# A change to a kernel

A Trainium2 kernel in raw Bass. Each change is traced through the code before it is run; then its result is given, and at the end why.

## The inputs

The reference program's inputs, by name, type and shape:

~~~text
x: float32 [4, 256, 256]
ctx_1024: float32 [4, 256, 128]
L0_attn_q_kernel: float32 [256, 2048]
L0_attn_k_kernel: float32 [256, 512]
L0_attn_v_kernel: float32 [256, 512]
L0_attn_out_kernel: float32 [2048, 256]
L0_xattn_Wq: float32 [128, 128]
L0_xattn_bq: float32 [128]
L0_xattn_Wk: float32 [128, 128]
L0_xattn_bk: float32 [128]
L0_ffn_shared_w1: float32 [2, 256, 176]
L0_ffn_shared_b1: float32 [2, 176]
L0_ffn_shared_w2: float32 [2, 176, 256]
L0_ffn_shared_b2: float32 [2, 256]
L0_ffn_routed_w1: float32 [16, 256, 176]
L0_ffn_routed_b1: float32 [16, 176]
L0_ffn_routed_w2: float32 [16, 176, 256]
L0_ffn_routed_b2: float32 [16, 256]
L0_ffn_centroids: float32 [16, 256]
L0_ffn_bias: float32 [16]
~~~

## The kernel

This version passes the check below. Parts that the changes do not touch are left out, as marked.

~~~python
from contextlib import ExitStack
import itertools
import numpy as np
import concourse.bass as bass
from concourse import mybir
F32 = mybir.dt.float32
F32R = mybir.dt.float32r
ALU = mybir.AluOpType
ACT = mybir.ActivationFunctionType
AX = mybir.AxisListType
P = 128
B, T, C = 4, 256, 256
KC = C // P
TT = T // P
NT = B * TT
H, HK, D = 16, 4, 128
G = H // HK
W = 128
SCALE = float(1.0 / np.sqrt(D))
MASKED = -1e30
CX = 128
CROSS = 2 * D + 64
NS, NR, KR, FF = 2, 16, 4, 176
NE = NS + NR
F = NE * FF
NC = -(-F // P)
LAST = F - (NC - 1) * P
UNGATED = NS * FF // P
TOP = NC - 1
UP_COLS = LAST + NR
DOWN_ROWS = LAST + NR + NS
NI = 2 * NC
AFTER = 3
EPS = 1e-5
THETA = 10000.0
N = B * T
HALF = 512
NEVER = -3e38
FAR = 3e38
I32 = mybir.dt.int32
RSQRT_BITS = 0x5F3759DF
NEWTON = 3
NEWTON_STEPS = 2 + 3 * NEWTON
SLOT_AT = {"q0": -1.25, "k0": -1, "q1": -0.75, "q2": -0.5, "q3": 1.75,
           "k1": 2.75, "q4": 4.75, "v1": 5.5, "v0": 6.5, "q5": 7.25, "q6": 7.75, "q7": 11,
           "n": 25.5, "m0": 26.5, "m1": 26.75, "y": 29.35}
WINDOW = -2.5
def in_window(at):
    w = int((at - WINDOW) // H)
    return w, at - H * w
SLOTS = sorted(SLOT_AT, key=lambda s: in_window(SLOT_AT[s])[1])
NSLOT = len(SLOTS)
LATE = [s for s in SLOTS if in_window(SLOT_AT[s])[0] == 1]
FILLS = [(turn, s) for turn in range(B + 1) for s in SLOTS if (turn if s in LATE else turn < B)]
ROPES = [s for s in SLOTS if s[0] in "kq"]
NROPE = len(ROPES)
SPLITS = [s for s in SLOTS if s[0] == "v"]
NSPLIT = len(SPLITS)
LAST_M = [s for s in SLOTS if s[0] == "m"][-1]
LAST_V = [s for s in SLOTS if s[0] == "v"][-1]
RING = 2
AHEAD = RING
WORK_AT = {
    "pe": {"score": 0, "slot": 0, "turn": 3, "values0": 7.25, "values1": 9, "out0": 9.25,
           "out1": 11},
    "act": {"next x": 11.6, "slot": 0, "exp": 0.74, "probs_hi": 3, "heads_hi0": 7.25, "heads_hi1": 9.25,
            "normed 1": 25.2, "normed 2": 28.95},
    "dve": {"slot": 0, "top": -0.5, "recip": 0.74, "probs_lo": 3, "heads_lo0": 7.25, "heads_lo1": 9,
            "residual": 22.75, "moments 1": 23, "moments 2": 26.75},
    "pool": {"next x": 11.7, "slot": 0, "normalise": 0.5, "norm 1": 22.75, "norm 2": 26.75, "keep": 28.75},
}
LATER = {"act": {"y": -0.05}, "dve": {"n": -0.5, "m0": -0.75, "m1": -0.25, "y": -0.25}}
PIECE_NAMES = ["q0", "k", "q1", "q2", "v", "q3", "o0", "o1", "o2", "o3"]
PIECE_AT = dict(zip(PIECE_NAMES, (-2.1, -2.05, -2.0, 2.2, 2.3, 5.4, 6.6, 8.1, 10.1, 12.1)))
ONCE_AT = {
    "pe": {"cross 0": -2.6, "cross 1": -2.4, "energy 0": -2.3, "energy 1": -2.25,
# ... lines 77 to 80 left out
            "e_top 2": 2.6, "e_rsum 2": 3.3, "e_top 3": 3.55, "e_rsum 3": 4.3},
    "pool": {"x": -2.45, "e_norm 0": -0.85, "e_norm 1": 0.6, "e_norm 2": 3.3, "e_norm 3": 4.4},
}
def window_order(engine):
    events = []
    for work, lag in WORK_AT[engine].items():
        if work == "slot":
            events += [(SLOT_AT[s] + lag + LATER.get(engine, {}).get(s, 0), work, s) for s in SLOTS if engine != "pool" or s in ROPES]
        elif work in ("residual", "keep") or " " in work:
            events.append((lag, work, 0))
        elif work[-1] in "01":
            events += [(G * g + lag, work, g) for g in range(HK)]
        else:
            events += [(h + lag, work, h) for h in range(H)]
    turns = [(in_window(at)[1], in_window(at)[0], work, of) for at, work, of in events]
    assert all(window in (0, 1) for _, window, _, _ in turns), engine
    turns += [(at, "once", name, 0) for name, at in ONCE_AT[engine].items()]
    if engine in ("act", "dve"):
        turns += [(PIECE_AT[name], "once", "piece", PIECE_NAMES.index(name)) for name in PIECE_NAMES]
    return [(window, work, of) for _, window, work, of in sorted(turns, key=lambda e: e[0])]
def take_turn(engine, b, windows, doers):
    for window, work, of in window_order(engine):
        if window not in windows:
            continue
        if window == "once":
            doers["once"](work, of)
        else:
            doers[work](b - window, of)
def slot_count(b, s):
    turn = b + (s in LATE)
    if isinstance(turn, int):
        return FILLS.index((turn, s)) + 1
    return NSLOT * turn - len(LATE) + SLOTS.index(s) + 1
def freed_count(b, s):
    turn, n = b + (s in LATE), SLOTS.index(s)
    if isinstance(turn, int):
        before = [i for i, (_, other) in enumerate(FILLS[:slot_count(b, s) - 1]) if (n - SLOTS.index(other)) % 2 == 0]
        return before[-1] + 1 if before else 0
    return NSLOT * turn - len(LATE) + n - 1
def rope_count(b, s):
    return NROPE * b + ROPES.index(s) + 1
def split_count(b, s):
    return NSPLIT * b + SPLITS.index(s) + 1
def head_count(b, h):
    return H * b + h + 1 + AHEAD
def place(engine, name):
    return ORDER[engine].index(name) + 1
def pv_count(b, g, blk):
    return 2 * HK * b + 2 * g + blk + 2
def half_of(i):
    return divmod(i, NC)
def rows_of(i):
    return LAST if i % NC == TOP else P
def up_cols(c):
    return UP_COLS if c == TOP else P
def down_rows(c):
    return DOWN_ROWS if c == TOP else P
def is_top(i):
    return i % NC == TOP
def nth_up(i):
    return i - i // NC
def step_of(u):
    return u + u // (NC - 1)
NU = 2 * (NC - 1)
def split_place(c):
    return 1 if c == TOP else c + 2
def gate_count(i):
    h, c = half_of(i)
    return h * (NC - UNGATED) + c - UNGATED + 1
def gate_parts(i):
    c = i % NC
    parts, row, end = [], max(c * P, NS * FF), c * P + rows_of(i)
    while row < end:
        expert = row // FF
        stop = min(end, (expert + 1) * FF)
        parts.append((expert - NS, row - c * P, stop - c * P))
        row = stop
    return parts
def down_count(i):
    return i + 1 - (i >= NC)
NORM_TILES = ((0, 4), (4, 6), (6, 7), (7, 8))
NORM_ORDER = [("stats", 0), ("var", 0), ("shift", 0), ("stats", 1), ("var", 1), ("stats", 2), ("shift", 1),
              ("var", 2), ("stats", 3), ("var", 3), ("shift", 2), ("shift", 3)]
STORED_BY_ACT = 6
BY_DVE = (0, 1, 7)
BY_ACT = (2, 3, 4, 5, 6)
def final_count(work, g):
    count = 0
    for w, n in NORM_ORDER:
        a, z = NORM_TILES[n]
        count += {"stats": z - a, "var": z - a, "shift": 2 if n < len(NORM_TILES) - 1 else 1}[w]
        if (w, n) == (work, g):
            return count
def gates_loaded(i):
    return 16 * sum(len(gate_parts(j)) for j in range(i % 3, i + 1, 3) if j % NC >= UNGATED)
def rope_tables():
    fraction = np.arange(0, D, 2, dtype=np.float32) / np.float32(D)
    timescale = np.float32(THETA) ** fraction
    angle = np.arange(T, dtype=np.float32)[:, None] / timescale[None, :]
    cos, sin = np.cos(angle).T, np.sin(angle).T
    cos_t = np.concatenate([cos, cos], 0)
    sin_t = np.concatenate([-sin, sin], 0)
    return cos_t, sin_t
def window_mask():
    p, j = np.arange(W)[:, None], np.arange(2 * W)[None, :]
    return np.where((j >= p) & (j <= p + W), np.float32(0), np.float32(MASKED)).astype(np.float32)
def decoder_layer(nc, x, xt, cross_0, cross_1, pieces, w1, w2, small, tables_c, ident_c, out, gates_d):
    es = ExitStack()
    with es:
        def sb(name, shape, dt=F32, where=es):
            return where.enter_context(nc.sbuf_tensor(name, shape, dt))
        def sem(name):
            return es.enter_context(nc.semaphore(name))
        bank = [es.enter_context(nc.psum_tensor(f"bank{i}", [P, HALF], F32)) for i in range(8)]
# ... lines 195 to 202 left out
        bn = sb("bn", [P, TT, 6])
        var_eps = sb("var_eps", [P, TT])
        negated = sb("negated", [P, 2, TT])
        newton = sb("newton", [P, 3, TT])
        factor = sb("factor", [P, TT])
        unused = sb("unused", [P, 1])
        small_sb = sb("small_sb", [P, NC + NR])
        b1_cols, gbias_sb = small_sb[:, 0:NC], small_sb[:, NC:NC + NR]
        ntop = sb("ntop", [P, 2, 2])
        psums = sb("psums", [P, RING, 2])
        rsums = sb("rsums", [P, RING, 2])
        ln_stats = sb("ln_stats", [P, NT, 6])
        ln_mv = sb("ln_mv", [P, NT, 2])
# ... lines 216 to 219 left out
        HT = NT // 2
        SC = NR + 4
# ... lines 222 to 229 left out
        att = ExitStack()
        to_256 = sb("to_256", [P, 24])
        stage = sb("stage", [P, 4, 1024], F32, att)
# ... lines 233 to 239 left out
        xT_hi = sb("xT_hi", [P, KC, T], F32R, att)
        xT_lo = sb("xT_lo", [P, KC, T], F32R, att)
        tables = sb("tables", [P, 2 * HALF], F32, att)
        cos_t, sin_t, mask = tables[:, 0:T], tables[:, T:2 * T], tables[:, 2 * T:2 * T + 2 * W]
        swapped = sb("swapped", [P, 2, HALF], F32, att)
        by_cos = sb("by_cos", [P, 2, HALF], F32, att)
        by_sin = sb("by_sin", [P, 2, HALF], F32, att)
        queryT = sb("queryT", [P, 4, 2, T], F32, att)
        keyT = sb("keyT", [P, HK, T], F32, att)
        scores = sb("scores", [P, 2, 3 * W], F32, att)
        probs = sb("probs", [P, RING, 3 * W], F32, att)
        nprobs = sb("nprobs", [P, RING, 3 * W], F32, att)
        v_hi = sb("v_hi", [P, TT, HK * D], F32R, att)
# ... lines 253 to 267 left out
        cross.close()
        wo_hi = sb("wo_hi", [P, H, C], F32R, att)
        wo_lo = sb("wo_lo", [P, H, C], F32R, att)
        att.close()
        x2T_hi = sb("x2T_hi", [P, KC, N], F32R)
        x2T_lo = sb("x2T_lo", [P, KC, N], F32R)
        raw = ExitStack()
        w1_raw = sb("w1_raw", [P, KC, F + NR], F32, raw)
        w2_raw = sb("w2_raw", [P, NC, C], F32, raw)
        raw.close()
        w1_lo = sb("w1_lo", [P, KC, F + NR], F32R)
        w2_lo = sb("w2_lo", [P, NC, C], F32R)
        left = 2 * KC * (H + 2 * HK) * D + TT * C - KC * (F + NR) - NC * C
        assert 2 * KC * N == 4096 and left >= 0
        pad = sb("pad", [P, left])
        EARLY = 9
# ... lines 284 to 294 left out
        GATE_ROWS = slice(LAST, LAST + NR + NS)
        ld_ident, ld_tables, ld_res = sem("ld_ident"), sem("ld_tables"), sem("ld_res")
        ld_xt, x_hi_done, x_done = sem("ld_xt"), sem("x_hi_done"), sem("x_done")
        ld_stage = [sem(f"ld_stage{i}") for i in range(4)]
        w_hi, w_lo = sem("w_hi"), sem("w_lo")
        projected, emptied = sem("projected"), sem("emptied")
        swap_done, rope_mul, rope_add = sem("swap_done"), sem("rope_mul"), sem("rope_add")
        split_hi = sem("split_hi")
        scored, score_read = sem("scored"), sem("score_read")
        exp_done, rsum_done, norm_done = sem("exp_done"), sem("rsum_done"), sem("norm_done")
        turned, pT_hi_done, pT_done = sem("turned"), sem("pT_hi_done"), sem("pT_done")
        pv_done, oT_hi_done, oT_done = sem("pv_done"), sem("oT_hi_done"), sem("oT_done")
        attn_done, res_done = sem("attn_done"), sem("res_done")
# ... lines 308 to 328 left out
        def heads4(t, j):
            return t[:, :, j * HALF:(j + 1) * HALF]
# ... lines 331 to 334 left out
        PIECES = [by_name[name] for name in PIECE_NAMES]
        def piece_low(e, name):
            e.wait_ge(w_lo, PIECE_NAMES.index(name) + 1)
        def stage_view(n):
            return stage[:, n % 4, :].rearrange("p (k n) -> p k n", k=PIECES[n][2])
        def place_of(c):
            n = split_place(c) - 1
            return (w_early, n) if n < EARLY else (w_late, n - EARLY)
        def w1_hi(c, k):
            t, at = place_of(c)
            return t[:, at, k * P:k * P + up_cols(c)]
        def w1_hi_both(c):
            t, at = place_of(c)
            return t[:, at, 0:KC * P].rearrange("p (k f) -> p k f", k=KC)[:, :, 0:up_cols(c)]
        def w2_hi(c):
            t, at = place_of(c)
            return t[0:down_rows(c), at, KC * P:KC * P + C]
        def w1_part(w, c, k=None):
            cols = slice(c * P, c * P + up_cols(c))
            return w[:, :, cols] if k is None else w[:, k, cols]
        def w2_part(w, c):
            return w[0:down_rows(c), c, :]
        W_CHUNKS = ((0, UNGATED), (UNGATED, 8), (8, 16), (16, TOP), (TOP, NC))
        def w_group(c):
            return [g for g, (a, z) in enumerate(W_CHUNKS) if a <= c < z][0]
# ... lines 360 to 363 left out
        Y_PLACE = [(6, 0), (6, 1), (7, 0), (7, 1), (0, 0), (0, 1), (1, 0), (5, 0)]
        def y_tile(t):
            b, half = Y_PLACE[t]
            return bank[b][:, half * C:(half + 1) * C]
        def starts_bank(t):
            return Y_PLACE[t][1] == 0
        def hid_of(i):
            h, c = half_of(i)
            return top_hid[h][0:DOWN_ROWS, :] if c == TOP else hid[:, nth_up(i) % 2, :]
        def is_last(b, g, blk):
            return isinstance(b, int) and b == B - 1 and g == HK - 1 and blk == 1
        def pv_of(b, g, blk):
            return prob_bank[1] if is_last(b, g, blk) else pv_bank
        E_BANK = [6, 7, 6, 7]
# ... lines 378 to 380 left out
        def _(sp):
# ... lines 382 to 394 left out
            def load_next_x(b):
                sp.wait_ge(x_done, b + 1)
                sp.dma_start(xraw[:].rearrange("p k t -> p (k t)"),
                             xt[bass.ds(b + 1, 1)].rearrange("a p n -> p (a n)")).then_inc(ld_xt, 16)
# ... lines 399 to 410 left out
            def store_gates(h):
                sp.wait_ge(gatesT_done, h + 1)
                sp.dma_start(gates_d[h], top_hid[h][LAST:LAST + NR, :]).then_inc(gates_out, 16)
                sp.wait_ge(gates_out, 16 * (h + 1))
            def load_gates(i):
                for expert, a, z in gate_parts(i):
                    sp.dma_start(gate_rows[a:z, i % 3, :],
                                 gates_d[i // NC, expert:expert + 1, :].broadcast_to((z - a, HALF))).then_inc(ld_gates[i % 3], 16)
            def store_x(t):
                if t in BY_DVE:
                    sp.wait_ge(x3_by_dve, BY_DVE.index(t) + 1)
                else:
                    sp.wait_ge(x3_by_act, BY_ACT.index(t) + 1)
                sp.dma_start(out_v[:, t, :], res[:, t, :]).then_inc(stored, 16)
            store_gates(0)
# ... lines 426 to 444 left out
        def _(e):
            def keep_busy(n):
                for _ in range(n):
                    nc.tensor.matmul(bank[2][:], idle_rows[:, 0:P], idle_rows[:, 0:HALF], start=True, stop=True)
            def three(o, sh, sl, mh, ml, first, last, **kw):
                nc.tensor.matmul(o, sh, mh, start=first, stop=False, **kw)
                nc.tensor.matmul(o, sh, ml, start=False, stop=False, **kw)
                return nc.tensor.matmul(o, sl, mh, start=False, stop=last, **kw)
            def up_top(h):
                e.wait_ge(w1_done, split_place(TOP))
                e.wait_ge(emptied, slot_count(2 * h + 1 if h else 2, "y"))
                if h == 1:
                    e.wait_ge(oT_done, pv_count(B - 1, HK - 1, 1))
                cols = slice(h * HALF, (h + 1) * HALF)
                for k in range(KC):
                    mm = three(top_bank[h][0:UP_COLS, :], w1_hi(TOP, k), w1_part(w1_lo, TOP, k),
                               x2T_hi[:, k, cols], x2T_lo[:, k, cols], k == 0, k == KC - 1)
                mm.then_inc(top_up_done, 1)
            def turn_logits(h):
                e.wait_ge(logits_out, h + 1)
                rows = slice(LAST, LAST + NR)
                for t in range(HT):
                    mm = nc.tensor.transpose(logits[:, t * NR:(t + 1) * NR], top_hid[h][rows, t * P:(t + 1) * P],
                                             ident[rows, rows])
                mm.then_inc(routed, 1)
            def turn_gates(h):
                e.wait_ge(gates_done, h + 1)
                for t in range(HT):
                    own = gates[:, h, t * (NR + NS):t * (NR + NS) + DOWN_ROWS]
                    mm = nc.tensor.transpose(gates_bank[0:DOWN_ROWS, t * P:(t + 1) * P], own, ident[:])
                mm.then_inc(gates_turned, 1)
# ... lines 476 to 511 left out
            def down_pair(i, u):
                return down_tiles(i, (2 * u, 2 * u + 1))
            def down_tiles(i, tiles):
                h, c = half_of(i)
                n, r = down_rows(c), i % 3
                for t in tiles:
                    tok = slice(t * P, (t + 1) * P)
                    mm = three(y_tile(HT * h + t), hid_hi[0:n, r, tok], hid_lo[0:n, r, tok], w2_hi(c), w2_part(w2_lo, c),
                               c == 0 and starts_bank(HT * h + t), c == NC - 1, skip_group_check=True)
                    if c == NC - 1:
                        mm.then_inc(y_tile_done, 1)
                return mm
            def slot(b, s):
                n, kind, j = SLOTS.index(s), s[0], int(s[1:] or 0)
                o = proj_bank[n % 2]
# ... lines 527 to 556 left out
            def score(b, h):
                s = h // 2
                needed = max((f"q{s}", f"k{h // 8}"), key=ROPES.index)
                e.wait_ge(rope_add, rope_count(b, needed))
                e.wait_ge(score_read, head_count(b, h - 2))
                q = queryT[:, s % 4, h % 2, :]
                o = score_bank[h % 2]
                nc.tensor.matmul(o[:, 0:W], q[:, 0:W], keyT[:, h // G, 0:W], start=True, stop=True)
                nc.tensor.matmul(o[:, W:3 * W], q[:, W:2 * W], keyT[:, h // G, :],
                                 start=True, stop=True).then_inc(scored, 1)
            def turn(b, h):
                if isinstance(b, int) and b == 0 and h == 0:
                    e.wait_ge(ld_ident, 16)
                e.wait_ge(norm_done, head_count(b, h))
                e.wait_ge(pT_done, head_count(b, h - 2))
                for k in range(3):
                    mm = nc.tensor.transpose(prob_bank[h % 2][:, k * W:(k + 1) * W],
                                             nprobs[:, h % RING, k * W:(k + 1) * W], ident[:])
                mm.then_inc(turned, 1)
# ... lines 576 to 607 left out
            def step(mm, name):
                assert ORDER["pe"][n[0]] == name, (ORDER["pe"][n[0]], name)
                n[0] += 1
                mm.then_inc(pe, 1)
            def after(engine, name):
                e.wait_ge({'act': act, 'dve': dve}[engine], place(engine, name))
            def once(work, of):
                if work[:-2] == "cross":
                    h = int(work[-1])
# ... lines 617 to 645 left out
            doers = {"slot": slot, "score": score, "turn": turn, "once": once,
                     "values0": lambda b, g: values(b, g, 0), "values1": lambda b, g: values(b, g, 1),
                     "out0": lambda b, g: project_out(b, g, 0), "out1": lambda b, g: project_out(b, g, 1)}
            e.wait_ge(idle_set, 1)
            keep_busy(1)
            take_turn("pe", 0, (0, "once"), doers)
            with e.Fori(1, B) as b:
                take_turn("pe", b, (0, 1), doers)
            z = B - 1
            score(z, 14)
            score(z, 15)
            turn(z, 11)
            up_top(0)
# ... lines 659 to 699 left out
        def _(e):
            def piece(n):
                e.wait_ge(ld_stage[n % 4], 16 * (n // 4 + 1))
                nc.scalar.copy(PIECES[n][0], stage_view(n)).then_inc(w_hi, 1)
            def split(c):
                if c == TOP:
                    e.wait_ge(rope_add, NROPE * B)
                    e.wait_ge(projected, max(slot_count(B - 1, s) for s in SLOTS if s[0] in "kqv"))
                if split_place(c) - 1 == EARLY:
                    e.wait_ge(pv_done, pv_count(B - 1, HK - 1, 1))
                g = w_group(c)
                e.wait_ge(ld_w[g], 32)
                nc.scalar.copy(w1_hi_both(c), w1_part(w1_raw, c)).then_inc(w1_hi_done, 1)
                nc.scalar.copy(w2_hi(c), w2_part(w2_raw, c)).then_inc(w2_hi_done, 1)
            def relu(i):
                u = nth_up(i)
                e.wait_ge(z_done, u + 1)
                if u >= 2:
                    e.wait_ge(hid_done, step_of(u - 2) + 1)
                nc.scalar.activation(hid[:, u % 2, :], z_bank[u % 3][:], ACT.Relu,
                                     bias=b1_cols[:, i % NC:i % NC + 1]).then_inc(relu_done, 1)
            def top_out(h):
                e.wait_ge(top_up_done, h + 1)
                nc.scalar.copy(top_hid[h][LAST:UP_COLS, :], top_bank[h][LAST:UP_COLS, :]).then_inc(logits_out, 1)
                nc.scalar.activation(top_hid[h][0:LAST, :], top_bank[h][0:LAST, :], ACT.Relu,
                                     bias=b1_cols[0:LAST, TOP:NC]).then_inc(top_relu_done, 1)
            def hid_high(i):
                h, c = half_of(i)
                if is_top(i):
                    e.wait_ge(gatesT_done, h + 1)
                    e.wait_ge(gated, gate_count(i))
                elif c < UNGATED:
                    e.wait_ge(relu_done, nth_up(i) + 1)
                else:
                    e.wait_ge(gated, gate_count(i))
                if i >= 3:
                    e.wait_ge(y_done, down_count(i - 3))
                nc.scalar.copy(hid_hi[0:down_rows(c), i % 3, :], hid_of(i)).then_inc(hid_hi_done, 1)
            def score_exp(h):
                e.wait_ge(routed, h + 1)
                nc.scalar.activation(sig[:].rearrange("p t r -> p (t r)"), logits, ACT.Exp, scale=-1.0).then_inc(score_exp_done, 1)
            def final_std(g):
                a, o = NORM_TILES[g]
                e.wait_ge(eps_set, 1)
                e.wait_ge(final, final_count("var", g))
                nc.scalar.activation(ln_std[:, a:o], ln_mv[:, a:o, 1:2].rearrange("p t a -> p (t a)"), ACT.Sqrt,
                                     bias=ln_eps[:, 0:1]).then_inc(std_done, 1)
            def final_scale(g, tiles):
                e.wait_ge(final, final_count("shift", g))
                for t in tiles:
                    if t in BY_ACT:
                        nc.scalar.activation(res[:, t, :], y_tile(t), ACT.Identity, bias=ln_shift[:, t:t + 1],
                                             scale=ln_rstd[:, t:t + 1]).then_inc(x3_by_act, 1)
            def split_x(b):
                e.wait_ge(ld_xt, 16 * (b + 1))
                nc.scalar.copy(xT_hi[:], xraw[:]).then_inc(x_hi_done, 1)
            def slot(b, s):
                n, kind, j = SLOTS.index(s), s[0], int(s[1:] or 0)
# ... lines 758 to 761 left out
                if kind == "y":
                    e.wait_ge(w_lo, len(PIECES))
                    e.sem_inc(act_passed, 1)
                    nc.scalar.copy(x2T_hi[:, :, bass.ds(b * T, T)],
                                   o[:].rearrange("p (k t) -> p k t", k=KC)).then_inc(x2_hi_done, 1)
                elif kind == "v":
                    nc.scalar.copy(v_hi[:, j, :], o[:]).then_inc(split_hi, 1)
                else:
                    r = ROPES.index(s)
                    if not (isinstance(b, int) and b == 0 and r < 2):
                        e.wait_ge(rope_mul, rope_count(b, s) - 2)
                    half = D // 2
                    nc.scalar.copy(swapped[0:half, r % 2, :], o[half:D, :])
                    nc.scalar.copy(swapped[half:D, r % 2, :], o[0:half, :]).then_inc(swap_done, 1)
            def softmax_exp(b, h):
                u, w = h % 2, h % RING
                e.wait_ge(score_read, head_count(b, h))
                e.wait_ge(norm_done, head_count(b, h - RING))
                nc.scalar.activation(probs[:, w, 0:W], scores[:, u, 0:W], ACT.Exp, bias=ntop[:, u, 0:1],
                                     scale=-1.0, accum_out=psums[:, w, 0:1])
                nc.scalar.activation(probs[:, w, W:3 * W], scores[:, u, W:3 * W], ACT.Exp, bias=ntop[:, u, 1:2],
                                     scale=-1.0, accum_out=psums[:, w, 1:2]).then_inc(exp_done, 1)
            def normed(b, which):
                m = 2 * b + which
                e.wait_ge(newton_done, NEWTON_STEPS * (m + 1))
                e.sem_inc(act_passed, 1)
                for t in range(TT):
                    ins = nc.scalar.activation(xln[:, t, :], xln[:, t, :], ACT.Identity, bias=newton[:, 2, t:t + 1],
                                               scale=newton[:, 0, t:t + 1])
                ins.then_inc(ln_done, 1)
            def probs_hi(b, h):
                e.wait_ge(turned, head_count(b, h))
                nc.scalar.copy(pT_hi[:, (h // G) % 2, :, h % G, :],
                               prob_bank[h % 2][:, 0:3 * W].rearrange("p (k q) -> p k q", k=3)).then_inc(pT_hi_done, 1)
            def heads_hi(b, g, blk):
                e.wait_ge(pv_done, pv_count(b, g, blk))
                nc.scalar.copy(oT_hi[:, blk, :], pv_of(b, g, blk)[:]).then_inc(oT_hi_done, 1)
            n = [0]
            def step(ins, name):
                assert ORDER["act"][n[0]] == name, (ORDER["act"][n[0]], name)
                n[0] += 1
                ins.then_inc(act, 1)
            def after(name):
                e.wait_ge(pe, place("pe", name))
            def after_dve(name):
                e.wait_ge(dve, place("dve", name))
            def once(work, of):
                if work == "x":
                    split_x(0)
# ... lines 811 to 826 left out
                    after(work)
                    step(nc.scalar.copy(attT[:, c, :, :].rearrange("p k r -> p (k r)"), bank[E_BANK[c]][:]), work)
            for s in (exp_done, pT_hi_done):
                e.sem_inc(s, AHEAD)
            for s in (oT_hi_done, pv_done):
                e.sem_inc(s, 1)
            doers = {"next x": lambda b, _: split_x(b + 1), "slot": slot, "exp": softmax_exp, "probs_hi": probs_hi, "once": once,
                     "heads_hi0": lambda b, g: heads_hi(b, g, 0), "heads_hi1": lambda b, g: heads_hi(b, g, 1),
                     "normed 1": lambda b, _: normed(b, 0), "normed 2": lambda b, _: normed(b, 1)}
            take_turn("act", 0, (0, "once"), doers)
            with e.Fori(1, B - 1) as b:
                take_turn("act", b, (0, 1), doers)
            take_turn("act", B - 1, (0, 1), dict(doers, **{"next x": lambda b, _: None}))
# ... lines 840 to 897 left out
            final_scale(2, [6])
            e.wait_ge(x3_by_act, len(BY_ACT))
            e.dma_start(out_v[:, STORED_BY_ACT, :], res[:, STORED_BY_ACT, :]).then_inc(stored, 16)
        @block.vector
        def _(e):
            low = lambda o, full, hi: nc.vector.tensor_tensor(o, full, hi.bitcast(F32), ALU.subtract)
            def piece(n):
                e.wait_ge(w_hi, n + 1)
                low(PIECES[n][1], stage_view(n), PIECES[n][0]).then_inc(w_lo, 1)
            def gate(i):
                if i % NC < UNGATED:
                    return
                if is_top(i):
                    e.wait_ge(top_relu_done, half_of(i)[0] + 1)
                else:
                    e.wait_ge(relu_done, nth_up(i) + 1)
                e.wait_ge(ld_gates[i % 3], gates_loaded(i))
                rows = slice(gate_parts(i)[0][1], rows_of(i))
                own = hid_of(i)[rows, :]
                nc.vector.tensor_tensor(own, own, gate_rows[rows, i % 3, :], ALU.mult).then_inc(gated, 1)
            def hid_low(i):
                n = down_rows(i % NC)
                e.wait_ge(hid_hi_done, i + 1)
                low(hid_lo[0:n, i % 3, :], hid_of(i), hid_hi[0:n, i % 3, :]).then_inc(hid_done, 1)
            def twice(h, u):
                e.wait_ge(y_done, down_count(NC * h + u))
                e.wait_ge(kept, 2 * h + 2)
                t = HT * h + 2 * u
                if not starts_bank(t + 1):
                    pair = bank[Y_PLACE[t][0]][:]
                    ins = nc.vector.scalar_tensor_tensor(pair, res[:, t:t + 2, :].rearrange("p t c -> p (t c)"), 2.0, pair,
                                                         ALU.mult, ALU.add)
                else:
                    for v in (t, t + 1):
                        ins = nc.vector.scalar_tensor_tensor(y_tile(v), res[:, v, :], 2.0, y_tile(v), ALU.mult, ALU.add)
                ins.then_inc(twice_done, 1)
            g = [0]
            def gating_step(ins):
                g[0] += 1
                ins.then_inc(gating, 1)
            def gating_settled():
                e.wait_ge(gating, g[0])
            def sigmoid(h):
                e.wait_ge(score_exp_done, h + 1)
                gating_step(nc.vector.tensor_scalar(sig[:], sig[:], 1.0, None, ALU.add))
                gating_settled()
                gating_step(nc.vector.reciprocal(sig[:], sig[:]))
                gating_settled()
                gating_step(nc.vector.tensor_tensor(choice[:, :, 0:NR], sig[:],
                                                    gbias_sb.rearrange("p (a r) -> p a r", a=1).broadcast_to((P, HT, NR)), ALU.add))
            def best_four():
                gating_settled()
                for t in range(HT):
                    ins = nc.vector.max(best[:, t, :], choice[:, t, 0:NR])
                gating_step(ins)
                gating_settled()
                gating_step(nc.vector.memset(best[:, :, KR:8], NEVER))
                gating_settled()
                for t in range(HT):
                    ins = nc.vector.match_replace(taken[:, t, :], best[:, t, :], choice[:, t, :], -NEVER)
                gating_step(ins)
# ... lines 959 to 973 left out
            def copy_gates(h):
                e.wait_ge(gates_turned, h + 1)
                if h == 0:
                    e.wait_ge(rope_add, NROPE * B)
                nc.vector.tensor_copy(top_hid[h][GATE_ROWS, :], gates_bank[GATE_ROWS, :]).then_inc(gatesT_done, 1)
            def slot(b, s):
                n, kind, j = SLOTS.index(s), s[0], int(s[1:] or 0)
                o = proj_bank[n % 2]
                if kind == "y":
                    e.wait_ge(x2_hi_done, b + 1)
                    tokens = bass.ds(b * T, T)
                    low(x2T_lo[:, :, tokens], o[:].rearrange("p (k t) -> p k t", k=KC), x2T_hi[:, :, tokens]).then_inc(emptied, 1)
                    return
                if kind == "n":
# ... lines 988 to 994 left out
                if kind == "v":
                    e.wait_ge(split_hi, split_count(b, s))
                    low(v_lo[:, j, :], o[:], v_hi[:, j, :]).then_inc(emptied, 1)
                    return
                r = ROPES.index(s)
                if isinstance(b, int) and b == 0 and r == 0:
                    e.wait_ge(ld_tables, 16)
                e.wait_ge(swap_done, rope_count(b, s))
                if not (isinstance(b, int) and b == 0 and r < 2):
                    e.wait_ge(rope_add, rope_count(b, s) - 2)
# ... lines 1005 to 1009 left out
            def mask_and_top(b, h):
                u = h % 2
                e.wait_ge(scored, H * b + h + 1)
                e.wait_ge(exp_done, head_count(b, h - 2))
                e.sem_inc(dve_passed, 1)
                o = score_bank[u]
                nc.vector.tensor_tensor_reduce(scores[:, u, 0:W], o[:, 0:W], mask[:, W:2 * W], -SCALE, FAR,
                                               ALU.add, ALU.min, ntop[:, u, 0:1])
                nc.vector.tensor_tensor_reduce(scores[:, u, W:3 * W], o[:, W:3 * W], mask, -SCALE, FAR,
                                               ALU.add, ALU.min, ntop[:, u, 1:2]).then_inc(score_read, 1)
            def recip(b, h):
                e.wait_ge(exp_done, head_count(b, h))
                nc.vector.reciprocal(rsums[:, h % RING, :], psums[:, h % RING, :]).then_inc(rsum_done, 1)
            def probs_lo(b, h):
                e.wait_ge(pT_hi_done, head_count(b, h))
                g = (h // G) % 2
                low(pT_lo[:, g, :, h % G, :], prob_bank[h % 2][:, 0:3 * W].rearrange("p (k q) -> p k q", k=3),
                    pT_hi[:, g, :, h % G, :]).then_inc(pT_done, 1)
            def heads_lo(b, g, blk):
                e.wait_ge(oT_hi_done, pv_count(b, g, blk))
                low(oT_lo[:, blk, :], pv_of(b, g, blk)[:], oT_hi[:, blk, :]).then_inc(oT_done, 1)
            def residual(b, _):
                e.wait_ge(attn_done, b + 1)
                if not (isinstance(b, int) and b == 0):
                    e.wait_ge(projected, slot_count(b - 1, "y"))
                    e.wait_ge(kept, b)
                nc.vector.tensor_tensor(xln[:], attn_bank[:].rearrange("p (t c) -> p t c", t=TT),
                                        res[:, bass.ds(b * TT, TT), :], ALU.add).then_inc(res_done, 1)
            def moments_of(b, which):
# ... lines 1039 to 1051 left out
                for t in range(TT):
                    ins = nc.vector.bn_aggr(moments[:, t, :], bn[:, t, :])
                ins.then_inc(aggr_done, 1)
                e.wait_ge(aggr_done, m + 1)
                var = moments[:, :, 1:2].rearrange("p t a -> p (t a)")
# ... lines 1057 to 1059 left out
            n = [0]
            def step(ins, name):
                assert ORDER["dve"][n[0]] == name, (ORDER["dve"][n[0]], name)
                n[0] += 1
                ins.then_inc(dve, 1)
            def after(name):
                e.wait_ge(pe, place("pe", name))
            def after_act(name):
                e.wait_ge(act, place("act", name))
            def once(work, of):
                if work == "piece":
                    piece(of)
# ... lines 1072 to 1101 left out
            f = [0]
            def final_step(ins):
                f[0] += 1
                ins.then_inc(final, 1)
            def final_stats(g):
                a, o = NORM_TILES[g]
                for t in range(a, o):
                    if t < 6:
                        e.wait_ge(y_tile_done, t - t % 2 + 2)
                    else:
                        e.wait_ge(y_tile_done, t + 1)
                    final_step(nc.vector.bn_stats(ln_stats[:, t, :], y_tile(t)))
                assert f[0] == final_count("stats", g)
            def final_var(g):
                a, o = NORM_TILES[g]
                e.wait_ge(final, final_count("stats", g))
                for t in range(a, o):
                    final_step(nc.vector.bn_aggr(ln_mv[:, t, :], ln_stats[:, t, :]))
                assert f[0] == final_count("var", g)
            def final_shift(g):
                a, o = NORM_TILES[g]
                e.wait_ge(std_done, g + 1)
                final_step(nc.vector.reciprocal(ln_rstd[:, a:o], ln_std[:, a:o]))
                e.wait_ge(final, f[0])
                if g < len(NORM_TILES) - 1:
                    final_step(nc.vector.scalar_tensor_tensor(ln_shift[:, a:o], ln_mv[:, a:o, 0:1].rearrange("p t a -> p (t a)"), -1.0,
                                                              ln_rstd[:, a:o], ALU.mult, ALU.mult))
                assert f[0] == final_count("shift", g)
            def final_norm(g):
                a, o = NORM_TILES[g]
                for t in range(a, o):
                    if t in BY_DVE:
                        nc.vector.tensor_scalar(res[:, t, :], y_tile(t), ln_mv[:, t, 0:1], ln_rstd[:, t:t + 1],
                                                ALU.subtract, ALU.mult).then_inc(x3_by_dve, 1)
            z = B - 1
            e.wait_ge(projected, max(slot_count(z, s) for s in SLOTS if s[0] in "kqv"))
# ... lines 1138 to 1208 left out
        def _(e):
            def slot(b, s):
                if s[0] not in "kq":
                    return
                r, j = ROPES.index(s), int(s[1])
                o = keyT[:, 2 * j:2 * j + 2, :] if s[0] == "k" else queryT[:, j % 4, :, :]
                e.wait_ge(rope_mul, rope_count(b, s))
                nc.gpsimd.tensor_tensor(o.rearrange("p a t -> p (a t)"), by_cos[:, r % 2, :], by_sin[:, r % 2, :],
                                        ALU.add).then_inc(rope_add, 1)
            def normalise(b, h):
                u = h % RING
                e.wait_ge(rsum_done, head_count(b, h))
                e.wait_ge(turned, head_count(b, h - RING))
                e.sem_inc(pool_passed, 1)
                nc.gpsimd.tensor_scalar(nprobs[:, u, 0:W], probs[:, u, 0:W], rsums[:, u, 0:1], 1.0, ALU.mult, ALU.mult)
                nc.gpsimd.tensor_scalar(nprobs[:, u, W:3 * W], probs[:, u, W:3 * W], rsums[:, u, 1:2], 1.0,
                                        ALU.mult, ALU.mult).then_inc(norm_done, 1)
            def up_low(c):
                e.wait_ge(w1_hi_done, split_place(c))
                nc.gpsimd.tensor_tensor(w1_part(w1_lo, c), w1_part(w1_raw, c), w1_hi_both(c).bitcast(F32),
                                        ALU.subtract).then_inc(w1_done, 1)
            def down_low(c):
                e.wait_ge(w2_hi_done, split_place(c))
                nc.gpsimd.tensor_tensor(w2_part(w2_lo, c), w2_part(w2_raw, c), w2_hi(c).bitcast(F32),
                                        ALU.subtract).then_inc(w2_done, 1)
            def split_low(c):
                up_low(c)
                down_low(c)
            def keep(b, _):
                e.wait_ge(ln_done, 2 * b + 2)
                e.sem_inc(pool_passed, 1)
                nc.gpsimd.tensor_copy(res[:, bass.ds(b * TT, TT), :], xln[:]).then_inc(kept, 1)
            def layer_norm(b, which):
                m = 2 * b + which
                done = [0]
                def settled(ins):
                    done[0] += 1
                    ins.then_inc(newton_done, 1)
                    e.wait_ge(newton_done, NEWTON_STEPS * m + done[0])
                e.wait_ge(moments_done, m + 1)
                e.sem_inc(pool_passed, 1)
                y = newton[:, 0, :]
                by_root = lambda a, n: a.rearrange("p (a t) -> p a t", a=1).broadcast_to((P, n, TT))
                settled(nc.gpsimd.tensor_scalar(y.bitcast(I32), var_eps[:].bitcast(I32), -0.5, float(RSQRT_BITS),
                                                ALU.mult, ALU.add))
                settled(nc.gpsimd.tensor_tensor(newton[:, 1:3, :], negated[:], by_root(y, 2), ALU.mult))
                for _ in range(NEWTON):
                    settled(nc.gpsimd.tensor_tensor(factor[:], y, newton[:, 1, :], ALU.mult))
                    e.sem_inc(pool_passed, 1)
                    settled(nc.gpsimd.tensor_scalar(factor[:], factor[:], 1.5, 1.0, ALU.add, ALU.mult))
                    settled(nc.gpsimd.tensor_tensor(newton[:], newton[:], by_root(factor[:], 3), ALU.mult))
                assert done[0] == NEWTON_STEPS
            def x_low(b):
                e.wait_ge(x_hi_done, b + 1)
                nc.gpsimd.tensor_tensor(xT_lo[:], xraw[:], xT_hi[:].bitcast(F32), ALU.subtract).then_inc(x_done, 1)
            def once(work, of):
                if work == "x":
                    x_low(0)
                    return
                c = int(work[-1])
                e.wait_ge(dve, place("dve", f"e_rsum {c}"))
                for t in range(TT):
                    ins = nc.gpsimd.tensor_scalar(e_exp[:, c, t, :], e_exp[:, c, t, :], e_rsum[:, c, t:t + 1], 1.0,
                                                  ALU.mult, ALU.mult)
                ins.then_inc(e_normed, 1)
            for s in (norm_done, turned):
                e.sem_inc(s, AHEAD)
            doers = {"next x": lambda b, _: x_low(b + 1), "once": once, "slot": slot, "normalise": normalise, "keep": keep, "norm 1": lambda b, _: layer_norm(b, 0),
                     "norm 2": lambda b, _: layer_norm(b, 1)}
            take_turn("pool", 0, (0, "once"), doers)
            with e.Fori(1, B - 1) as b:
                take_turn("pool", b, (0, 1), doers)
            take_turn("pool", B - 1, (0, 1), dict(doers, **{"next x": lambda b, _: None}))
            z = B - 1
# ... lines 1283 to 1298 left out
def once_order(engine, steps):
    return [n for w in sorted(ONCE_AT[engine], key=ONCE_AT[engine].get) for n in steps.get(w, [w])]
ORDER = {
# ... lines 1302 to 1328 left out
def kernel(**inputs):
# ... lines 1330 to 1333 left out
    for name, a in laid_out(inputs).items():
        a = np.ascontiguousarray(a)
        arrays[f"in_{name}"] = a
        args.append(nc.dram_tensor(f"in_{name}", a.shape, mybir.dt.from_np(a.dtype), kind="ExternalInput").ap())
    out = nc.dram_tensor("out", (B, T, C), F32, kind="ExternalOutput").ap()
    gates_d = nc.dram_tensor("gates_d", (2, NR, HALF), F32, kind="Internal").ap()
# ... lines 1340 to 1343 left out
~~~

## The check

Each version is built for the chip and then run in the instruction-level simulator with its race detector on. The run must end, and the outputs must be finite and agree with the reference within bounds. A version can fail by a data race, a semaphore race, a deadlock, NaN or inf, wrong values, a read of memory that it has not written, or a refusal by the build. The simulator fills memory that was never written with NaN and refuses most reads of bytes that still belong to an earlier tile.

## Change 1, to the kernel above

~~~diff
--- before.py
+++ after.py
@@ -41,7 +41,7 @@
 RSQRT_BITS = 0x5F3759DF
 NEWTON = 3
 NEWTON_STEPS = 2 + 3 * NEWTON
-SLOT_AT = {"q0": -1.25, "k0": -1, "q1": -0.75, "q2": -0.5, "q3": 1.75,
+SLOT_AT = {"q0": -1.5, "k0": -1.25, "q1": -0.75, "q2": -0.5, "q3": 1.75,
            "k1": 2.75, "q4": 4.75, "v1": 5.5, "v0": 6.5, "q5": 7.25, "q6": 7.75, "q7": 11,
            "n": 25.5, "m0": 26.5, "m1": 26.75, "y": 29.35}
 WINDOW = -2.5
@@ -63,11 +63,11 @@
 WORK_AT = {
     "pe": {"score": 0, "slot": 0, "turn": 3, "values0": 7.25, "values1": 9, "out0": 9.25,
            "out1": 11},
-    "act": {"next x": 11.6, "slot": 0, "exp": 0.74, "probs_hi": 3, "heads_hi0": 7.25, "heads_hi1": 9.25,
+    "act": {"next x": 11.6, "slot": 0, "high": 1.2, "exp": 0.74, "probs_hi": 3, "heads_hi0": 7.25, "heads_hi1": 9.25,
             "normed 1": 25.2, "normed 2": 28.95},
     "dve": {"slot": 0, "top": -0.5, "recip": 0.74, "probs_lo": 3, "heads_lo0": 7.25, "heads_lo1": 9,
             "residual": 22.75, "moments 1": 23, "moments 2": 26.75},
-    "pool": {"next x": 11.7, "slot": 0, "normalise": 0.5, "norm 1": 22.75, "norm 2": 26.75, "keep": 28.75},
+    "pool": {"next x": 11.7, "slot": 0, "low": 0.35, "normalise": 0.5, "norm 1": 22.75, "norm 2": 26.75, "keep": 28.75},
 }
 LATER = {"act": {"y": -0.05}, "dve": {"n": -0.5, "m0": -0.75, "m1": -0.25, "y": -0.25}}
 PIECE_NAMES = ["q0", "k", "q1", "q2", "v", "q3", "o0", "o1", "o2", "o3"]
@@ -84,7 +84,9 @@
 def window_order(engine):
     events = []
     for work, lag in WORK_AT[engine].items():
-        if work == "slot":
+        if work in ("high", "low"):
+            events += [(SLOT_AT[s] + lag, work, s) for s in ROPES]
+        elif work == "slot":
             events += [(SLOT_AT[s] + lag + LATER.get(engine, {}).get(s, 0), work, s) for s in SLOTS if engine != "pool" or s in ROPES]
         elif work in ("residual", "keep") or " " in work:
             events.append((lag, work, 0))
@@ -206,6 +208,7 @@
         newton = sb("newton", [P, 3, TT])
         factor = sb("factor", [P, TT])
         unused = sb("unused", [P, 1])
+        q_lo = sb("q_lo", [P, 4, 2, W], F32R)
         small_sb = sb("small_sb", [P, NC + NR])
         b1_cols, gbias_sb = small_sb[:, 0:NC], small_sb[:, NC:NC + NR]
         ntop = sb("ntop", [P, 2, 2])
@@ -243,7 +246,8 @@
         cos_t, sin_t, mask = tables[:, 0:T], tables[:, T:2 * T], tables[:, 2 * T:2 * T + 2 * W]
         swapped = sb("swapped", [P, 2, HALF], F32, att)
         by_cos = sb("by_cos", [P, 2, HALF], F32, att)
-        by_sin = sb("by_sin", [P, 2, HALF], F32, att)
+        q_hi = sb("q_hi", [P, 4, 2, W], F32R, att)
+        by_sin = swapped
         queryT = sb("queryT", [P, 4, 2, T], F32, att)
         keyT = sb("keyT", [P, HK, T], F32, att)
         scores = sb("scores", [P, 2, 3 * W], F32, att)
@@ -271,6 +275,7 @@
         att.close()
         x2T_hi = sb("x2T_hi", [P, KC, N], F32R)
         x2T_lo = sb("x2T_lo", [P, KC, N], F32R)
+        k_hi, k_lo = ([t[:, :, b * T:(b + 1) * T] for b in (B - 2, B - 1)] for t in (x2T_hi, x2T_lo))
         raw = ExitStack()
         w1_raw = sb("w1_raw", [P, KC, F + NR], F32, raw)
         w2_raw = sb("w2_raw", [P, NC, C], F32, raw)
@@ -298,6 +303,7 @@
         ld_stage = [sem(f"ld_stage{i}") for i in range(4)]
         w_hi, w_lo = sem("w_hi"), sem("w_lo")
         projected, emptied = sem("projected"), sem("emptied")
+        high_done, low_done = sem("high_done"), sem("low_done")
         swap_done, rope_mul, rope_add = sem("swap_done"), sem("rope_mul"), sem("rope_add")
         split_hi = sem("split_hi")
         scored, score_read = sem("scored"), sem("score_read")
@@ -367,6 +373,8 @@
             return bank[b][:, half * C:(half + 1) * C]
         def starts_bank(t):
             return Y_PLACE[t][1] == 0
+        def second_queries(j):
+            return queryT[:, j % 4, :, W:2 * W]
         def hid_of(i):
             h, c = half_of(i)
             return top_hid[h][0:DOWN_ROWS, :] if c == TOP else hid[:, nth_up(i) % 2, :]
@@ -562,8 +570,13 @@
                 q = queryT[:, s % 4, h % 2, :]
                 o = score_bank[h % 2]
                 nc.tensor.matmul(o[:, 0:W], q[:, 0:W], keyT[:, h // G, 0:W], start=True, stop=True)
-                nc.tensor.matmul(o[:, W:3 * W], q[:, W:2 * W], keyT[:, h // G, :],
-                                 start=True, stop=True).then_inc(scored, 1)
+                if isinstance(b, int) and b == 0:
+                    mm = nc.tensor.matmul(o[:, W:3 * W], q[:, W:2 * W], keyT[:, h // G, :], start=True, stop=True)
+                else:
+                    e.wait_ge(low_done, rope_count(b, needed))
+                    mm = three(o[:, W:3 * W], q_hi[:, s % 4, h % 2, :], q_lo[:, s % 4, h % 2, :],
+                               k_hi[h // 8][:, h // G % 2, :], k_lo[h // 8][:, h // G % 2, :], True, True)
+                mm.then_inc(scored, 1)
             def turn(b, h):
                 if isinstance(b, int) and b == 0 and h == 0:
                     e.wait_ge(ld_ident, 16)
@@ -769,10 +782,21 @@
                 else:
                     r = ROPES.index(s)
                     if not (isinstance(b, int) and b == 0 and r < 2):
-                        e.wait_ge(rope_mul, rope_count(b, s) - 2)
+                        e.wait_ge(rope_add, rope_count(b, s) - 2)
                     half = D // 2
                     nc.scalar.copy(swapped[0:half, r % 2, :], o[half:D, :])
                     nc.scalar.copy(swapped[half:D, r % 2, :], o[0:half, :]).then_inc(swap_done, 1)
+            def high(b, s):
+                if isinstance(b, int) and b == 0:
+                    return
+                j = int(s[1])
+                e.wait_ge(rope_add, rope_count(b, s))
+                if s[0] == "k":
+                    e.wait_ge(w_lo, len(PIECES))
+                    ins = nc.scalar.copy(k_hi[j], keyT[:, 2 * j:2 * j + 2, :])
+                else:
+                    ins = nc.scalar.copy(q_hi[:, j % 4, :, :], second_queries(j))
+                ins.then_inc(high_done, 1)
             def softmax_exp(b, h):
                 u, w = h % 2, h % RING
                 e.wait_ge(score_read, head_count(b, h))
@@ -830,7 +854,8 @@
                 e.sem_inc(s, AHEAD)
             for s in (oT_hi_done, pv_done):
                 e.sem_inc(s, 1)
-            doers = {"next x": lambda b, _: split_x(b + 1), "slot": slot, "exp": softmax_exp, "probs_hi": probs_hi, "once": once,
+            e.sem_inc(high_done, NROPE)
+            doers = {"next x": lambda b, _: split_x(b + 1), "slot": slot, "high": high, "exp": softmax_exp, "probs_hi": probs_hi, "once": once,
                      "heads_hi0": lambda b, g: heads_hi(b, g, 0), "heads_hi1": lambda b, g: heads_hi(b, g, 1),
                      "normed 1": lambda b, _: normed(b, 0), "normed 2": lambda b, _: normed(b, 1)}
             take_turn("act", 0, (0, "once"), doers)
@@ -1215,6 +1240,16 @@
                 e.wait_ge(rope_mul, rope_count(b, s))
                 nc.gpsimd.tensor_tensor(o.rearrange("p a t -> p (a t)"), by_cos[:, r % 2, :], by_sin[:, r % 2, :],
                                         ALU.add).then_inc(rope_add, 1)
+            def low_parts(b, s):
+                if isinstance(b, int) and b == 0:
+                    return
+                j = int(s[1])
+                e.wait_ge(high_done, rope_count(b, s))
+                if s[0] == "k":
+                    ins = nc.gpsimd.tensor_tensor(k_lo[j], keyT[:, 2 * j:2 * j + 2, :], k_hi[j].bitcast(F32), ALU.subtract)
+                else:
+                    ins = nc.gpsimd.tensor_tensor(q_lo[:, j % 4, :, :], second_queries(j), q_hi[:, j % 4, :, :].bitcast(F32), ALU.subtract)
+                ins.then_inc(low_done, 1)
             def normalise(b, h):
                 u = h % RING
                 e.wait_ge(rsum_done, head_count(b, h))
@@ -1273,7 +1308,8 @@
                 ins.then_inc(e_normed, 1)
             for s in (norm_done, turned):
                 e.sem_inc(s, AHEAD)
-            doers = {"next x": lambda b, _: x_low(b + 1), "once": once, "slot": slot, "normalise": normalise, "keep": keep, "norm 1": lambda b, _: layer_norm(b, 0),
+            e.sem_inc(low_done, NROPE)
+            doers = {"next x": lambda b, _: x_low(b + 1), "once": once, "slot": slot, "low": low_parts, "normalise": normalise, "keep": keep, "norm 1": lambda b, _: layer_norm(b, 0),
                      "norm 2": lambda b, _: layer_norm(b, 1)}
             take_turn("pool", 0, (0, "once"), doers)
             with e.Fori(1, B - 1) as b:
~~~

### Trace

1. The hunks, in order.
 - `SLOT_AT`: q0 goes to -1.5 and k0 to -1.25.
 - `WORK_AT`: "high" on act (lag 1.2) and "low" on pool (lag 0.35). `window_order` emits both for `ROPES`.
 - New `q_lo` (1024 fp32 elements, 4 KiB per partition) at top level.
 - New `q_hi` takes the size of `by_sin`, and `by_sin` becomes an alias of `swapped`.
 - `k_hi`, `k_lo`: views of `x2T_hi`/`x2T_lo` at the tokens of batches 2 and 3.
 - Semaphores `high_done`, `low_done`, each pre-raised by `NROPE`. Helper `second_queries`.
 - PE `score`: the second matmul becomes `three(...)` unless b is the integer 0.
 - ACT `slot` waits on `rope_add` instead of `rope_mul`. `high` and `low_parts` are added.

2. Slot order. Folded positions are q0 -1.5, k0 -1.25, q1 -0.75, q2 -0.5, q3 1.75, k1 2.75, q4 4.75, v1 5.5, v0 6.5, q5 7.25, q6 7.75, n 9.5, m0 10.5, m1 10.75, q7 11, y 13.35. `SLOTS` keeps its order, so bank parity and `ROPES` (q0 k0 q1 q2 q3 k1 q4 q5 q6 q7, `NROPE` 10) stay. No index shifts.

3. Does aliasing `by_sin` to `swapped` lose data? ACT writes `swapped[:, r % 2]` after `e.wait_ge(rope_add, rope_count(b, s) - 2)`, that is, after Pool has read that parity's `by_sin`. DVE multiplies after `swap_done`; the multiply lines themselves are partly left out. The stricter ACT wait covers the alias on what is printed.

4. Can Pool's `low` wait and ACT deadlock? Around a trip's start, Pool runs slot q0 (-1.5), normalise 14 (-1.5), slot k0 (-1.25), low q0 (-1.15), low k0 (-0.9), slot q1 (-0.75). ACT runs slot q0, exp 14 (-1.26), slot k0, slot q1, slot q2 (-0.5), high q0 (-0.3), exp 15 (-0.26), high k0 (-0.05). ACT slot q2 needs `rope_add` through k0, which Pool issues before low q0. Exp 15 needs normalise 13, at -2.5. High q0 and high k0 need only those same adds. Midway, low k1 (3.1) waits for high k1 (3.95); exp 3 (3.74) before it needs normalise 1 (1.5). For q7, low 11.35 waits for high 12.2, and exp 11 (11.74) needs normalise 9 (9.5). No cycle appears.

5. Are the `high_done` and `low_done` counts met by the right increments? Both start at 10, and trip 1's q0 asks for 11. Each is raised by one engine in `ROPES` order. The numbers agree for batches 1 to 3. Batch 0 issues no `high` or `low`, so every count up to 10 is met at once.

6. Which batch-0 scores, then, avoid the split operands? The branch tests `isinstance(b, int) and b == 0`. On PE, the integer call is `take_turn("pe", 0, (0, "once"), doers)`, window 0 only. `in_window(13)`: 15.5 // 16 = 0. `in_window(14)`: 16.5 // 16 = 1, at -2. `in_window(15)`: window 1, at -1. Heads 0 to 13 of batch 0 take the old matmul. Heads 14 and 15 belong to window 1 and run in `with e.Fori(1, B) as b:` as `doers[work](b - window, of)`. There b is the loop's run-time value, so b - 1 is not a Python integer even on trip 1, where its value is 0. They take the `else` branch.

7. What does that branch read on trip 1? For h = 14, s = 7, `needed` is q7, and `e.wait_ge(low_done, rope_count(b, needed))` asks for 10*0 + 9 + 1 = 10. The pre-raise satisfies it. PE then reads `q_hi[:, 3, 0, :]`, `q_lo[:, 3, 0, :]`, `k_hi[1][:, 1, :]` and `k_lo[1][:, 1, :]`. Could anything have written them? `high` and `low_parts` for q7 (12.2 and 11.35) and for k1 (3.95 and 3.1) all lie in window 0; batch 0 calls them with the integer 0 and both `return`. Trip 1's own q7 high comes at 12.2, long after -2, and `q_hi` slot 3 is first filled by trip 1's q3 high at 2.95. Nothing in program or semaphore order puts a write before the read.

8. What lies in those bytes? `q_lo` is a fresh top-level tensor with no earlier write printed, so its slot 3 is unwritten. `q_hi` has the same lack under its own name. `k_hi[1]` is `x2T_hi[:, :, 768:1024]`. `x2T_hi` is allocated after `att.close()`, and the assertion `2 * KC * N == 4096` matches `stage`'s 4*1024 elements, so the pair appears to overlay `stage`, whose bytes hold weight pieces. The read uses the name `x2T_hi` before any write under that name. It is a read of unwritten memory together with a read of another tensor's data.

9. Is a race there too? Piece o3 (n = 9) goes to `stage[:, 1, :]`, elements 1024 to 2047, and `x2T_hi` k = 1 of batch 3 is elements 1792 to 2047 on that overlay. Score 14 waits on `rope_add`, `score_read` of head 12 and `low_done`. DVE's top 12 (11.5) precedes DVE's piece 9 (12.1), so none of these visibly follows that DMA. A race with the load is possible, but the load lines are left out; the unwritten operand is certain on every schedule.

10. Remaining places. Does y of batch 2 overwrite `k_hi[0]` too early? It runs at 13.3 of trip 3, after `projected` from PE, which follows score 7 (7). Closed by PE order. `k_hi` writes over `stage` wait `e.wait_ge(w_lo, len(PIECES))`. Rewriting `q_hi[0]` for q4 follows PE's slot q4 (4.75), issued after score 1 and awaited through `projected` and `rope_add`. The Pool subtractions use SBUF only, which fits the Trainium skill's PSUM page, where GpSimd has no PSUM access. `three` writes 256 fp32 columns within one bank, and its first matmul has `start=True`. The space total cannot be formed with lines left out.

11. Weighing. The certain fault is trip 1's scores for heads 14 and 15 of batch 0, which use high and low parts that no instruction has produced. The simulator would refuse the read of stale or unwritten bytes; if it only let NaN through, NaN would reach the softmax. A race with the last piece load ranks behind. The forecast is a read of memory never written or still holding another tensor's data.

Verdict before the run: it reads memory that it has not written, or goes out of bounds (chance of passing: 4 in 100).

### Result

The version failed with a data race.

~~~text
RaceCondition: Single-core race (core 0)
READ(x2T_hi) without proper synchronization with prior op WRITE(stage) that updates ld_stage1 to 48, but this READ only waited on ld_stage1 >= 32. The prior op is SDMA packets on HWDGE queue of SP (qSPDynamicHW) engines 0,1,2,3,4,5,6,7,8,9,10,11,12,13,14,15 (#15 on engine 0).
Prior Instruction I-73 :  SP DMACopy wait:S[w_lo]>=6 out=[dt.float32@stage_set+1024:[[4096, 128], [1, 1024]]] in=[dt.float32@in_pieces_set+1179648:[[1024, 128], [1, 1024]]] queue=qSPDynamicHW mode=Copy oob_is_err=True cce_op=AluOpType.bypass single_packet=False ant_dge_precooked=True  update:S[ld_stage1]+=16
Current Instruction I-662 :  PE Matmult wait:S[low_done]>=R[PE_tmp_652] out=[dt.float32@bank2_set+128:[[512, 128], [1, 256]]] in=[dt.float32r@x2T_hi_set+1792:[[2048, 128], [1, 256]], dt.float32r@q_hi_set+768:[[1024, 128], [1, 128]]] start_tensor_calc=True stop_tensor_calc=False tile_size=(128, 128) tile_position=(0, 0) 
~~~

## Trying a fix

Step 9 found this race: the write is piece o3's load, raising `ld_stage1` to 48; I-662, the PE read at `x2T_hi` 1792 and `q_hi` 768, is step 7's head 14. A repair must make batch 0 a Python integer there; peeling trip 1 keeps the split for later batches.

~~~diff
--- before.py
+++ after.py
@@ -663,5 +663,6 @@
             keep_busy(1)
             take_turn("pe", 0, (0, "once"), doers)
-            with e.Fori(1, B) as b:
+            take_turn("pe", 1, (0, 1), doers)
+            with e.Fori(2, B) as b:
                 take_turn("pe", b, (0, 1), doers)
             z = B - 1
~~~

Window 1 of the peeled trip gets the integer 0, so heads 14 and 15 of batch 0 read `queryT` and `keyT`. Later trips find `q_hi` slot 3 and `k_hi[1]` filled. Integer forms of `slot_count` and `freed_count` follow the actual fills. The risks are left-out PE lines that treat integers differently, and late weight splits that likely overlay the old `by_sin` space. Both seem likely to hold. Chance of passing: 77 in 100.

The patched version passed the check.

The run confirms that making batch 0 an integer in PE's trip 1 is enough for the simulator; the patched version was not run on a chip. It cures the fault: heads 14 and 15 read what Pool wrote, and batches 1 to 3 keep the split. It costs a second unrolled PE window. "A repair must make batch 0 a Python integer" is too strong: a branch on the head would also remove the read, though heads 14 and 15 would then lose the split in every batch. The overlay risk was a guess at left-out lines.

## Why change 1 failed

The rule, from the message and in agreement with the Trainium skill's DMA page, is that a read of what an SP DMA's load overwrites, unless the load is itself ordered after that read, needs a wait that orders it after that DMA's completion, directly or through other engines' waits. The pre-raise of `low_done` met its wait with no producer, so the wait ordered nothing. Before the change every score read `queryT` and `keyT`, ordered by the `rope_add` wait.

A chip would be harmed: on trip 1 those operands hold no batch-0 keys or queries, whatever the timing.

The trace in hindsight. Step 9 fell short and step 11 went wrong. Step 9 named the very piece and elements but called the race only possible, and step 11 ranked it behind the unwritten operand. The forecast took the simulator's refusal of the read to come before the race report.

The missing order does not depend on a schedule. ACT and DVE take piece 9 at 12.1, while head 14's `score_read` wait reaches back to top 12 at 11.5. On the new path to `k_hi`, the only printed wait for all pieces, `e.wait_ge(w_lo, len(PIECES))`, stands in `high`, which batch 0 skips. So the race was as certain as the unwritten operand.

Step 4 says that high k0 needs only the adds, but it also waits on `w_lo`; all pieces are split before the loop, so no deadlock follows. Steps 5 to 7 hold and give the root. The second fault, the unproduced `q_hi`, `q_lo`, `k_hi` and `k_lo`, was never reported by a run. It is absent from the patched version too, where heads 14 and 15 of batch 0 use the plain matmul and those of later batches read parts made one trip earlier.

To carry over. When a branch for the first batch tests for a Python integer, list which of that batch's work falls in the loop's window and check every pre-raised semaphore it meets. When an operand overlays a load buffer, a read that nothing, no wait direct or through another engine, orders after the load or before it is as certain a finding as unwritten contents.
